# A change to a kernel

A Trainium2 kernel in raw Bass. Each change is traced through the code before it is run; then its result is given, and at the end why.

## The inputs

The reference program's inputs, by name, type and shape:

~~~text
L0_attn_x: float32 [2, 1024, 256]
L0_attn_norm_w: float32 [256]
L0_attn_norm_b: float32 [256]
L0_attn_x_proj_w: float32 [256, 256]
L0_attn_dt_proj_w: float32 [256, 128]
L0_attn_dt_proj_b: float32 [256]
L0_attn_A_log: float32 [256, 64]
L0_attn_D_param: float32 [256]
L0_attn_out_proj_w: float32 [256, 256]
L0_ffn_gate_w: float32 [64, 256]
L0_ffn_gate_bias: float32 [64]
L0_ffn_w_up_shared: float32 [256, 512]
L0_ffn_w_down_shared: float32 [512, 256]
L0_ffn_w1_experts: float32 [64, 256, 128]
L0_ffn_w2_experts: float32 [64, 128, 256]
~~~

## The kernel

This version passes the check below. Parts that the changes do not touch are left out, as marked.

~~~python
import numpy as np
import concourse.bass as bass
from concourse import mybir
from contextlib import ExitStack
P = 128
T = 2048
NBATCH = 2
L = T // NBATCH
D = 256
N = 64
RANK = 128
PERIOD = 64
EXPERTS, TOPK, GROUPS, TOPG = 64, 6, 8, 4
INTER, SHARED = 128, 512
SCALE = 2.5
EPS = 1e-5
BIG = 1e30
TT = T // P
BLK = 8
CH = D // BLK
PAIRS = CH // 2
SL = NBATCH * PAIRS
GRP = 8
PRE = 1
NPRE = PRE * SL
LATE = (BLK - 1) * SL + 3
MPI = 15
MBUF = 3
NPAIR = MPI * (BLK - 1 - PRE)
NMT = 2 * NPAIR
NXT = NMT + 4
DLEAD, GLEAD = 2, 3
YSTEP = (0, 3, 6, 8, 10, 12, 14, 16, 16)
assert LATE == (BLK - 1) * SL + GLEAD and NMT >= (T * TOPK + EXPERTS * (P - 1)) // P
PARTS = 3
PLOAD = 16 * (2 * PARTS + 1)
RING = 12
def state_space_and_experts(nc, x, xprojT, dtT, vecs, A_l, outT, gateT, gbias, w_up, w_down, w_exp, out):
    f32, bf16 = mybir.dt.float32, mybir.dt.bfloat16
    i32, u32 = mybir.dt.int32, mybir.dt.uint32
    ALU, ACT, AX = mybir.AluOpType, mybir.ActivationFunctionType, mybir.AxisListType
    ctx = ExitStack()
    with ctx:
        def sb(name, shape, dt=f32):
            return ctx.enter_context(nc.sbuf_tensor(name, shape, dt))
        def sem(name):
            return ctx.enter_context(nc.semaphore(name))
        parts_d = nc.dram_tensor("parts_d", (2, PARTS, D + CH, T), bf16, kind="Internal").ap()
        xg_d = nc.dram_tensor("xg_d", (NXT * P, D), f32, kind="Internal").ap()
        xs_d = nc.dram_tensor("xs_d", (T, D), f32, kind="Internal").ap()
        yg_d = nc.dram_tensor("yg_d", (NMT * P, D), f32, kind="Internal").ap()
        ys_d = nc.dram_tensor("ys_d", (D, NBATCH, L), f32, kind="Internal").ap()
        map_d = nc.dram_tensor("map_d", (2 * P, 1), u32, kind="Internal").ap()
        X = sb("X", [P, TT, D])
        XN = sb("XN", [P, TT, D])
# ... lines 56 to 61 left out
        Aneg = sb("Aneg", [P, P + PAIRS])
        Acur = sb("Acur", [P, NBATCH, PAIRS])
        B2 = sb("B2", [P, T])
        CB = sb("CB", [P, NBATCH, PERIOD, 32])
        H = sb("H", [P, 2 * GRP, L])
        U = sb("U", [P, 4, L])
        GS = sb("GS", [P, 2, L])
        PD = sb("PD", [PARTS * CH, NBATCH, L], bf16)
        PG = sb("PG", [PARTS * CH, NBATCH, L], bf16)
        sel = sb("sel", [PARTS * CH, PAIRS, P], bf16)
        YS = sb("YS", [P, 2, P])
        XG = sb("XG", [P, MBUF, 2, D])
        WE = sb("WE", [P, MBUF, 2, 2 * INTER + D])
        W1 = WE[:, :, :, 0:2 * INTER].rearrange("p a u (k i) -> p a u k i", k=2)
        W2 = WE[:, :, :, 2 * INTER:]
        XT = sb("XT", [P, 2, 2, P])
        RL = sb("RL", [P, 2, P])
        AS = sb("AS", [P, 2, P])
        YO = sb("YO", [P, MBUF, 2, D])
        ps = ctx.enter_context(nc.psum_tensor("ps", [P, 8, 512], f32))
# ... lines 82 to 90 left out
        dtg = H[:, 11:13, :]
# ... lines 92 to 95 left out
        wup = WE[:, 0, :, :]
# ... lines 97 to 105 left out
        OH = [H[:, 8 + k // 2, k % 2 * 512:(k % 2 + 1) * 512].bitcast(bf16) for k in range(TOPK)]
# ... lines 107 to 130 left out
        xs_stored = sem("xs_stored")
        zeros_stored = sem("zeros_stored")
        zero_set = sem("zero_set")
        consts = sem("consts")
# ... lines 135 to 153 left out
        parts_stored = sem("parts_stored")
# ... lines 155 to 162 left out
        pchain = sem("pchain")
        aneg_ready = sem("aneg_ready")
        dt_bcast = sem("dt_bcast")
        g_bcast = sem("g_bcast")
        a_ready = sem("a_ready")
        g_used = sem("g_used")
        u_pool = sem("u_pool")
        scan_done = sem("scan_done")
# ... lines 171 to 173 left out
        moe_xT = sem("moe_xT")
        moe_L1 = sem("moe_L1")
        moe_relu = sem("moe_relu")
        moe_sq = sem("moe_sq")
        moe_L2 = sem("moe_L2")
        moe_out = sem("moe_out")
# ... lines 180 to 187 left out
        s_parts = [sem(f"parts_loaded{b}") for b in range(2)]
        s_ys = [sem(f"y_stored{b}") for b in range(2)]
        s_mx = [sem(f"moe_loaded{b}") for b in range(MBUF)]
        s_mo = [sem(f"moe_stored{b}") for b in range(MBUF)]
# ... lines 192 to 194 left out
        def row(n):
            return WE[:, n % RING // 4, n % 4 // 2, n % 2 * D:(n % 2 + 1) * D]
        def at_least_0(value):
            return max(value, 0) if isinstance(value, int) else value
        def vector_tile(i):
            return i < NPRE or i >= LATE or i % 4 == 3
        def on_gpsimd(it, c):
            return not vector_tile(it * SL + c) if isinstance(it, int) else c % 4 != 3
        def by_gpsimd(it, c):
            if isinstance(it, int):
                return sum(not vector_tile(i) for i in range(it * SL + c))
            return (it - PRE) * (SL // 4 * 3) + c // 4 * 3 + min(c % 4, 3)
        def gs_slot(it, c):
            return by_gpsimd(it if isinstance(it, int) else PRE, c) % 2
        def two_g(it, c):
            return isinstance(it, int) and (it * SL + c < NPRE or it * SL + c >= LATE)
        def a_tile(c):
            return ps[:, 2 * (c % 2):2 * (c % 2) + 2, :].rearrange("p a c -> p (a c)")
        def beyond(it, c):
            return isinstance(it, int) and it * SL + c >= BLK * SL
        block = ctx.enter_context(nc.Block())
        JOBS = ([("xnT", q, "act") for q in range(8)] + [("logit", q, "act") for q in range(2)]
# ... lines 217 to 219 left out
        JN = {(k, q): n for n, (k, q, _) in enumerate(JOBS)}
        def job_bank(n):
            return n % 8 if n < 32 else 2 + (n - 32) % 6
        assert JN["dpre", 3] == 25 and JN["dt", 0] == 32
        SH_CUT = (14, 28, 2 * TT)
        STORED = [0, 6, 12, 24]
        def evac_no(n):
            return sum(1 for _, _, c in JOBS[:n + 1] if c == JOBS[n][2])
        @block.sync
        def _(sp):
# ... lines 230 to 253 left out
            def load_parts(block_no, b):
                sp.dma_start(Acur[:, b, :], Aneg[:, bass.ds(block_no * PAIRS, PAIRS)]).then_inc(s_parts[b], 16)
                for kind, dst in ((0, PD), (1, PG)):
                    for a in range(PARTS):
                        sp.dma_start(dst[a * CH:(a + 1) * CH, b, :],
                                     parts_d[kind, a, bass.ds(block_no * CH, CH), b * L:(b + 1) * L])\
                            .then_inc(s_parts[b], 16)
            for q in range(4):
# ... lines 262 to 265 left out
                if q == 2:
                    sp.wait_ge(parts_stored, 16 * STORED[2])
                    sp.wait_ge(aneg_ready, 2)
                    load_parts(0, 0)
                for kind in range(2):
                    sp.wait_ge(split_ready, 2 * q + kind + 1)
                    for a in range(PARTS):
                        src = (prt[:, kind, :] if a == 2 else prt3[:, 2 * kind + a, :])
                        sp.dma_start(parts_d[kind, a, h * P:(h + 1) * P, b * L:(b + 1) * L], src)\
                            .then_inc(parts_stored, 16)
                        if h == 1:
                            sp.dma_start(parts_d[kind, a, D:D + CH, b * L:(b + 1) * L], src[0:CH, :])\
                                .then_inc(parts_stored, 16)
            sp.wait_ge(parts_stored, 16 * (24 + 12))
            def load_expert(m, par):
                sp.dma_start(XG[:, par, :, :],
                             xg_d[bass.ds(m * 2 * P, 2 * P), :].rearrange("(u p) d -> p u d", p=P))\
                    .then_inc(s_mx[par], 16)
                for u in range(2):
                    e = sp.value_load(emap[0:1, bass.ds(m * 2 + u, 1)], min_val=0, max_val=EXPERTS - 1)
                    sp.dma_start(WE[:, par, u, :],
                                 w_exp[bass.ds(e, 1)].rearrange("e p n -> (e p) n")).then_inc(s_mx[par], 16)
            def store_group(F, blk, s):
                par = s // GRP % 2
                sp.wait_ge(y_evac, F + 1)
                b, half = (s // PAIRS), (s // GRP) % 2
                for d2 in range(2):
                    dst = ys_d.rearrange("(k w g q) b (r c) -> k w b q r g c", k=BLK, w=2, q=2, r=PERIOD)
                    dst = dst[bass.ds(blk, 1), half, b, d2].rearrange("k r g c -> (k r) g c")
                    src = YS[d2:P - 1 + d2:2, par, :].rearrange("r (g c) -> r g c", g=GRP)
                    sp.dma_start(dst, src).then_inc(s_ys[par], 16)
            def body(it, moe):
                for s in range(SL):
                    if s % PAIRS == 0:
                        if not beyond(it, s + PAIRS):
                            sp.wait_ge(scan_done, it * SL + s)
                            load_parts(it + s // PAIRS, 1 - s // PAIRS)
                    j = s // 2
                    if moe and s % 2 == 0 and j < MPI:
                        m = (it - PRE) * MPI + j
                        sp.wait_ge(moe_L2, m + 1)
                        load_expert(m + 2, (j + 2) % MBUF)
                    if s % GRP == GRP - 1:
                        F = it * 4 + s // GRP - 1
                        if not (isinstance(F, int) and F < 0):
                            ps_, pblk = ((s - GRP), it) if s >= GRP else (s - GRP + SL, it - 1)
                            store_group(F, pblk, ps_)
                    if moe and s % 2 == 1 and 1 <= j <= MPI:
                        sp.wait_ge(moe_out, (it - PRE) * MPI + j + 2)
                        sp.dma_start(yg_d[bass.ds(((it - PRE) * MPI + j - 1) * 2 * P, 2 * P), :]
                                     .rearrange("(u p) d -> p u d", p=P),
                                     YO[:, (j - 1) % MBUF, :, :]).then_inc(s_mo[(j - 1) % MBUF], 16)
# ... lines 318 to 345 left out
            sp.wait_ge(s_parts[0], PLOAD * BLK)
        @block.gpsimd
        def _(pool):
# ... lines 349 to 354 left out
            pool.wait_ge(pchain, 2)
            for a in range(PARTS):
                pool.wait_ge(consts, a + 1)
                v = sel[a * CH:(a + 1) * CH, :, :].rearrange("p j (h n) -> p j h n", h=2)
                nc.gpsimd.affine_select(out=v, in_=v, compare_op=ALU.not_equal, fill=1.0, base=0,
                                        pattern=[[-2, PAIRS], [-1, 2], [0, N]], channel_multiplier=1)\
                    .then_inc(consts, 1)
            pool.wait_ge(consts, 4)
# ... lines 363 to 381 left out
            def scatter(k, t):
                pool.indirect_dma_start(xg_d, bass.IndirectOffsetOnAxis(ap=slot[:, k, t:t + 1].bitcast(u32), axis=0),
                                        XN[:, t, :], None).then_inc(scattered, 16)
            def body(it):
                for s in range(SL):
                    c = s + GLEAD
                    if not beyond(it, c) and on_gpsimd(it, c):
                        pool.wait_ge(g_used, 2 * (it * SL + c) + 2)
                        pool.wait_ge(scan_done, it * SL + c - 3)
                        b = c // PAIRS % NBATCH
                        nc.gpsimd.tensor_tensor(U[:, c % 4, :], GS[:, gs_slot(it, c), :], B2[:, b * L:(b + 1) * L],
                                                ALU.mult).then_inc(u_pool, 1)
            def add_shared(first, last):
                for t in range(first, last):
                    pool.wait_ge(sh_copied, t + 1)
                    nc.gpsimd.tensor_tensor(X[:, t, :], shared_out[t % 2], X[:, t, :], ALU.add).then_inc(sh_ready, 1)
# ... lines 398 to 422 left out
        def _(act):
# ... lines 424 to 471 left out
            def decay(it, c):
                b, pair = c // PAIRS % NBATCH, c % PAIRS
                if pair == 0:
                    act.wait_ge(s_parts[b], (it + c // SL + 1) * PLOAD)
                act.wait_ge(dt_bcast, it * SL + c + 1)
                nc.scalar.activation(a_tile(c), a_tile(c), ACT.Exp, scale=Acur[:, b, pair:pair + 1]).then_inc(a_ready, 1)
            def copy_g(it, c, k):
                act.wait_ge(g_bcast, 2 * (it * SL + c) + k + 1)
                if k == 0:
                    act.wait_ge(u_pool, by_gpsimd(it, c) + 1)
                nc.scalar.copy(GS[:, gs_slot(it, c), 512 * k:512 * k + 512], ps[:, 4, :]).then_inc(g_used, 1)
            def evac_group(F, par):
                if isinstance(F, int) and F < 0:
                    return
                act.wait_ge(y_filled, F + 1)
                act.wait_ge(s_ys[par], at_least_0((F - par) * 16))
                nc.scalar.copy(YS[:, par, :], ps[:, 7, 0:P]).then_inc(y_evac, 1)
            def body(it, moe):
                for s in range(SL):
                    j, c = s // 2, s + GLEAD
                    m = (it - PRE) * MPI + j
                    if not beyond(it, s + DLEAD):
                        decay(it, s + DLEAD)
                    if moe and s % 2 == 0 and j < MPI:
                        act.wait_ge(moe_T, m + 1)
                        nc.scalar.copy(XT[:, :, :, :].rearrange("p u k t -> p (u k t)"), ps[:, 6, :]).then_inc(moe_xT, 1)
                    if moe and s % 2 == 1 and j < MPI:
                        act.wait_ge(moe_L1, m + 1)
                        nc.scalar.activation(RL[:, :, :], ps[:, 5, 0:2 * P].rearrange("p (u t) -> p u t", u=2), ACT.Relu)\
                            .then_inc(moe_relu, 1)
                    copies = not beyond(it, c) and on_gpsimd(it, c)
                    if copies:
                        copy_g(it, c, 0)
                    if moe and s % 2 == 0 and 1 <= j <= MPI:
                        act.wait_ge(moe_L2, m + 1)
                        act.wait_ge(s_mo[(j - 1) % MBUF], (it - PRE) * (16 * MPI // MBUF) + (j - 1) // MBUF * 16 + 16)
                        nc.scalar.copy(YO[:, (j - 1) % MBUF, :, :].rearrange("p u d -> p (u d)"), ps[:, 6, :])\
                            .then_inc(moe_out, 1)
                    if copies:
                        copy_g(it, c, 1)
                    if s % GRP == GRP - 1:
                        evac_group(it * 4 + s // GRP - 1, (s // GRP - 1) % 2)
# ... lines 514 to 522 left out
        def _(dve):
            count = [0]
            def link(ins):
                count[0] += 1
                ins.then_inc(chain, 1)
                dve.wait_ge(chain, count[0])
            V = nc.vector
# ... lines 530 to 555 left out
            dve.wait_ge(consts, 9)
# ... lines 557 to 663 left out
            for q in range(4):
# ... lines 665 to 678 left out
                V.tensor_tensor(dtg[:, 1, :], dtg[:, 0, :], xn2T[:, h, b * L:(b + 1) * L], ALU.mult)\
# ... lines 680 to 692 left out
            def product(it, c):
                b, i = c // PAIRS % NBATCH, it * SL + c
                dve.wait_ge(scan_done, at_least_0(i - 3))
                if two_g(it, c):
                    dve.wait_ge(g_bcast, 2 * i + 2)
                    V.tensor_tensor(U[:, c % 4, :].rearrange("p (a c) -> p a c", a=2), ps[:, 4:6, :],
                                    B2[:, b * L:(b + 1) * L].rearrange("p (a c) -> p a c", a=2), ALU.mult)\
                        .then_inc(g_used, 2)
                else:
                    for k in range(2):
                        dve.wait_ge(g_bcast, 2 * i + k + 1)
                        V.tensor_tensor(U[:, c % 4, 512 * k:512 * k + 512], ps[:, 4, :],
                                        B2[:, b * L + 512 * k:b * L + 512 * k + 512], ALU.mult).then_inc(g_used, 1)
            def scan(it, s):
                i = it * SL + s
                if isinstance(it, int) and i == GRP:
                    dve.wait_ge(parts_stored, 16 * (24 + 12))
                if s % GRP == 0:
                    dve.wait_ge(y_filled, at_least_0(it * 4 + s // GRP - 1))
                if on_gpsimd(it, s):
                    dve.wait_ge(u_pool, by_gpsimd(it, s) + 3)
                else:
                    dve.wait_ge(g_used, 2 * i + 2)
                dve.wait_ge(a_ready, i + 1)
                V.tensor_tensor_scan(H[:, (s // GRP % 2) * GRP + s % GRP, :],
                                     a_tile(s), U[:, s % 4, :], 0.0, ALU.mult, ALU.add).then_inc(scan_done, 1)
            def body(it, moe):
                for s in range(SL):
                    scan(it, s)
                    j, c = s // 2, s + GLEAD
                    if moe and s % 2 == 0 and 1 <= j <= MPI:
                        dve.wait_ge(moe_relu, (it - PRE) * MPI + j)
                        V.tensor_tensor(AS[:, :, :], RL[:, :, :], ps[:, 5, 0:2 * P].rearrange("p (u t) -> p u t", u=2),
                                        ALU.mult).then_inc(moe_sq, 1)
                    if not beyond(it, c) and not on_gpsimd(it, c):
                        product(it, c)
                    if isinstance(it, int) and it == BLK - 1 and s >= 1:
                        for n in range(TT * TOPK * (s - 1) // (SL - 1), TT * TOPK * s // (SL - 1)):
                            combine(n)
            def combine(n):
                t, k = n // TOPK, n % TOPK
                dve.wait_ge(s_g[n % RING], 16 * (n // RING + 1))
                if n:
                    dve.wait_ge(comb, n)
                else:
                    dve.wait_ge(x_again, 16)
                V.scalar_tensor_tensor(XN[:, t, :], row(n), wn[:, t, k:k + 1], XN[:, t, :], ALU.mult, ALU.add)\
                    .then_inc(comb, 1)
            for c in range(GLEAD):
                product(0, c)
# ... lines 743 to 764 left out
        def _(pe):
# ... lines 766 to 786 left out
            for n, (kind, q, _) in enumerate(JOBS):
# ... lines 788 to 835 left out
                else:
                    if q == 0:
                        pe.wait_ge(oh_ready, TOPK)
                        pe.wait_ge(consts, 9)
# ... lines 840 to 845 left out
            def y_rows(F, s, first, last):
                b = s // PAIRS
                hb = H[:, (s // GRP % 2) * GRP:(s // GRP % 2) * GRP + GRP, :]\
                    .rearrange("p g (c r) -> p g c r", r=PERIOD)
                if first == 0:
                    pe.wait_ge(scan_done, (F + 1) * GRP)
                    pe.wait_ge(y_evac, F)
                for i in range(first, last):
                    for j in range(4):
                        o = ps[32 * j:32 * j + 32, 7, 0:P].rearrange("p (g c) -> p g c", g=GRP)
                        ins = mm(o, CB[:, b, 16 * j + i, :], hb[:, :, :, 16 * j + i], start=(i == 0), stop=(i == 15))
                if last == 16:
                    ins.then_inc(y_filled, 1)
            def bcast_dt(it, c):
                b, pair = c // PAIRS % NBATCH, c % PAIRS
                if pair == 0:
                    pe.wait_ge(s_parts[b], (it + c // SL + 1) * PLOAD)
                pe.wait_ge(scan_done, at_least_0(it * SL + c - 1))
                for k in range(2):
                    ins = mm(ps[:, 2 * (c % 2) + k, :], sel[:, pair, :], PD[:, b, 512 * k:512 * k + 512],
                             start=True, stop=True)
                ins.then_inc(dt_bcast, 1)
            def bcast_g(it, c, halves):
                b, pair = c // PAIRS % NBATCH, c % PAIRS
                if pair == 0 and halves[0] == 0:
                    pe.wait_ge(s_parts[b], (it + c // SL + 1) * PLOAD)
                if isinstance(it, int) and it * SL + c == LATE:
                    pe.wait_ge(moe_sq, NPAIR)
                for k in halves:
                    if k == 0 or not two_g(it, c):
                        pe.wait_ge(g_used, 2 * (it * SL + c) + k)
                    mm(ps[:, 4 + k if two_g(it, c) else 4, :], sel[:, pair, :], PG[:, b, 512 * k:512 * k + 512],
                       start=True, stop=True).then_inc(g_bcast, 1)
            def body(it, moe):
                for s in range(SL):
                    j, c = s // 2, s + GLEAD
                    m = (it - PRE) * MPI + j
                    par = j % MBUF
                    if not beyond(it, s + DLEAD):
                        bcast_dt(it, s + DLEAD)
                    if moe and s % 2 == 0 and j < MPI:
                        pe.wait_ge(s_mx[par], (m - par) * 16 + 48)
                        pe.wait_ge(moe_out, m + 1)
                        for n in range(4):
                            ins = nc.tensor.transpose(ps[:, 6, n * P:(n + 1) * P],
                                                      XG[:, par, n // 2, n % 2 * P:(n % 2 + 1) * P], ident[:, :])
                        ins.then_inc(moe_T, 1)
                    if moe and s % 2 == 1 and j < MPI:
                        pe.wait_ge(moe_xT, m + 1)
                        for u in range(2):
                            for k in range(2):
                                ins = mm(ps[:, 5, u * P:(u + 1) * P], W1[:, par, u, k, :], XT[:, u, k, :],
                                         start=(k == 0), stop=(k == 1))
                        ins.then_inc(moe_L1, 1)
                    F = it * 4 + s // GRP - 1
                    if not (isinstance(F, int) and F < 0) and s % GRP < GRP - 1:
                        y_rows(F, (s // GRP * GRP - GRP) % SL, YSTEP[s % GRP], YSTEP[s % GRP + 1])
                    if not beyond(it, c):
                        bcast_g(it, c, (0, 1) if two_g(it, c) else (0,))
                    if moe and s % 2 == 0 and 1 <= j <= MPI:
                        pe.wait_ge(moe_sq, m)
                        if j < MPI:
                            pe.wait_ge(moe_xT, m + 1)
                        for u in range(2):
                            ins = mm(ps[:, 6, u * D:(u + 1) * D], AS[:, u, :], W2[:, (j - 1) % MBUF, u, :],
                                     start=True, stop=True)
                        ins.then_inc(moe_L2, 1)
                    if not beyond(it, c) and not two_g(it, c):
                        bcast_g(it, c, (1,))
            for c in range(GLEAD):
                bcast_g(0, c, (0, 1))
            for c in range(DLEAD):
                bcast_dt(0, c)
            for it in range(PRE):
# ... lines 920 to 924 left out
            pe.wait_ge(g_used, 2 * BLK * SL)
# ... lines 926 to 934 left out
def kernel(**inputs):
# ... lines 936 to 940 left out
    def rows(m):
        return m.reshape(2, P, -1).transpose(1, 0, 2)
# ... lines 943 to 958 left out
    args = [nc.dram_tensor(k, v.shape, mybir.dt.from_np(v.dtype), kind="ExternalInput").ap() for k, v in arrays.items()]
    args.append(nc.dram_tensor("out_dram", (T, D), mybir.dt.float32, kind="ExternalOutput").ap())
# ... lines 961 to 964 left out
~~~

## The check

Each version is built for the chip and then run in the instruction-level simulator with its race detector on. The run must end, and the outputs must be finite and agree with the reference within bounds. A version can fail by a data race, a semaphore race, a deadlock, NaN or inf, wrong values, a read of memory that it has not written, or a refusal by the build. The simulator fills memory that was never written with NaN and refuses most reads of bytes that still belong to an earlier tile.

## Change 1, to the kernel above

~~~diff
--- before.py
+++ after.py
@@ -23,17 +23,22 @@
 GRP = 8
 PRE = 1
 NPRE = PRE * SL
-LATE = (BLK - 1) * SL + 3
+LATE = (BLK - 1) * SL + 8
+COMB = 9
 MPI = 15
 MBUF = 3
 NPAIR = MPI * (BLK - 1 - PRE)
 NMT = 2 * NPAIR
 NXT = NMT + 4
-DLEAD, GLEAD = 2, 3
+DLEAD, GLEAD, ULEAD = 2, 4, 3
+SUB = 4
+NPK = 4
+NGS = 6
+GSLEAD = 8
 YSTEP = (0, 3, 6, 8, 10, 12, 14, 16, 16)
-assert LATE == (BLK - 1) * SL + GLEAD and NMT >= (T * TOPK + EXPERTS * (P - 1)) // P
+assert LATE == (BLK - 1) * SL + GSLEAD and NMT >= (T * TOPK + EXPERTS * (P - 1)) // P
 PARTS = 3
-PLOAD = 16 * (2 * PARTS + 1)
+ROWS = PARTS * 2 * SUB
 RING = 12
 def state_space_and_experts(nc, x, xprojT, dtT, vecs, A_l, outT, gateT, gbias, w_up, w_down, w_exp, out):
     f32, bf16 = mybir.dt.float32, mybir.dt.bfloat16
@@ -45,10 +50,11 @@
             return ctx.enter_context(nc.sbuf_tensor(name, shape, dt))
         def sem(name):
             return ctx.enter_context(nc.semaphore(name))
-        parts_d = nc.dram_tensor("parts_d", (2, PARTS, D + CH, T), bf16, kind="Internal").ap()
+        parts_d = nc.dram_tensor("parts_d", (2, PARTS, D, T), bf16, kind="Internal").ap()
         xg_d = nc.dram_tensor("xg_d", (NXT * P, D), f32, kind="Internal").ap()
         xs_d = nc.dram_tensor("xs_d", (T, D), f32, kind="Internal").ap()
         yg_d = nc.dram_tensor("yg_d", (NMT * P, D), f32, kind="Internal").ap()
+        g_d = nc.dram_tensor("g_d", (D, NBATCH, L), f32, kind="Internal").ap()
         ys_d = nc.dram_tensor("ys_d", (D, NBATCH, L), f32, kind="Internal").ap()
         map_d = nc.dram_tensor("map_d", (2 * P, 1), u32, kind="Internal").ap()
         X = sb("X", [P, TT, D])
@@ -66,9 +72,8 @@
         H = sb("H", [P, 2 * GRP, L])
         U = sb("U", [P, 4, L])
         GS = sb("GS", [P, 2, L])
-        PD = sb("PD", [PARTS * CH, NBATCH, L], bf16)
-        PG = sb("PG", [PARTS * CH, NBATCH, L], bf16)
-        sel = sb("sel", [PARTS * CH, PAIRS, P], bf16)
+        PK = sb("PK", [P, NPK, 512], bf16)
+        sel = sb("sel", [P, SUB, P], bf16)
         YS = sb("YS", [P, 2, P])
         XG = sb("XG", [P, MBUF, 2, D])
         WE = sb("WE", [P, MBUF, 2, 2 * INTER + D])
@@ -93,6 +98,7 @@
         prt = H[:, 15, :].bitcast(bf16).rearrange("p (a t) -> p a t", a=2)
         XN2 = H[:, 8:12, :].rearrange("p a (b c) -> p (a b) c", c=D)
         prt3 = GS[:, :, :].rearrange("p a t -> p (a t)").bitcast(bf16).rearrange("p (a t) -> p a t", a=4)
+        gslot = [X[:, 4 * n:4 * n + 4, :].rearrange("p a d -> p (a d)") for n in range(4)] + [GS[:, 0, :], GS[:, 1, :]]
         wup = WE[:, 0, :, :]
         wdn = WE[:, 1, :, :].rearrange("p u (k m) -> p (u k) m", k=2)
         hid = [WE[:, 2, 0, :], WE[:, 2, 1, :], XG[:, 0, :, :].rearrange("p u d -> p (u d)"),
@@ -185,7 +191,11 @@
         fin_free = sem("fin_free")
         comb = sem("comb")
         out_ready = sem("out_ready")
-        s_parts = [sem(f"parts_loaded{b}") for b in range(2)]
+        s_acur = [sem(f"decay_rates_loaded{b}") for b in range(2)]
+        s_pk = [sem(f"parts_loaded{n}") for n in range(NPK)]
+        s_gs = [sem(f"g_rows_loaded{n}") for n in range(NGS)]
+        g_stored = sem("g_stored")
+        sel_ready = sem("sel_ready")
         s_ys = [sem(f"y_stored{b}") for b in range(2)]
         s_mx = [sem(f"moe_loaded{b}") for b in range(MBUF)]
         s_mo = [sem(f"moe_stored{b}") for b in range(MBUF)]
@@ -204,10 +214,16 @@
             if isinstance(it, int):
                 return sum(not vector_tile(i) for i in range(it * SL + c))
             return (it - PRE) * (SL // 4 * 3) + c // 4 * 3 + min(c % 4, 3)
+        def by_vector(it, c):
+            if isinstance(it, int):
+                return sum(vector_tile(i) for i in range(it * SL + c))
+            return NPRE + (it - PRE) * (SL // 4) + c // 4
         def gs_slot(it, c):
-            return by_gpsimd(it if isinstance(it, int) else PRE, c) % 2
+            return by_gpsimd(it if isinstance(it, int) else PRE, c) % NGS
         def two_g(it, c):
             return isinstance(it, int) and (it * SL + c < NPRE or it * SL + c >= LATE)
+        def half_g(it, c):
+            return not two_g(it, c) and not on_gpsimd(it, c)
         def a_tile(c):
             return ps[:, 2 * (c % 2):2 * (c % 2) + 2, :].rearrange("p a c -> p (a c)")
         def beyond(it, c):
@@ -222,7 +238,7 @@
             return n % 8 if n < 32 else 2 + (n - 32) % 6
         assert JN["dpre", 3] == 25 and JN["dt", 0] == 32
         SH_CUT = (14, 28, 2 * TT)
-        STORED = [0, 6, 12, 24]
+        STORED = [0, 6, 12, 18]
         def evac_no(n):
             return sum(1 for _, _, c in JOBS[:n + 1] if c == JOBS[n][2])
         @block.sync
@@ -251,13 +267,21 @@
             sp.wait_ge(map_stored, 32)
             sp.dma_start(emap[:, :], map_d.rearrange("a b -> b a")).then_inc(map_loaded, 16)
             sp.wait_ge(map_loaded, 16)
-            def load_parts(block_no, b):
-                sp.dma_start(Acur[:, b, :], Aneg[:, bass.ds(block_no * PAIRS, PAIRS)]).then_inc(s_parts[b], 16)
-                for kind, dst in ((0, PD), (1, PG)):
-                    for a in range(PARTS):
-                        sp.dma_start(dst[a * CH:(a + 1) * CH, b, :],
-                                     parts_d[kind, a, bass.ds(block_no * CH, CH), b * L:(b + 1) * L])\
-                            .then_inc(s_parts[b], 16)
+            def load_rates(block_no, b):
+                sp.dma_start(Acur[:, b, :], Aneg[:, bass.ds(block_no * PAIRS, PAIRS)]).then_inc(s_acur[b], 16)
+            def load_sub(block_no, q):
+                b, ch = q // (PAIRS // SUB), q % (PAIRS // SUB) * 2 * SUB
+                for g in range(4):
+                    t0 = b * L + 512 * (g % 2)
+                    sp.dma_start(PK[32 * g:32 * g + ROWS, q % NPK, :],
+                                 parts_d[g // 2, :, bass.ds(block_no * CH + ch, 2 * SUB), t0:t0 + 512])\
+                        .then_inc(s_pk[q % NPK], 16)
+            def load_g(block_no, c, slot_no):
+                b, pair = c // PAIRS % NBATCH, c % PAIRS
+                for d2 in (1, 0):
+                    sp.dma_start(gslot[slot_no][d2 * N:(d2 + 1) * N, :],
+                                 g_d[bass.ds(block_no * CH + 2 * pair + d2, 1), b, :].broadcast_to((N, L)))\
+                        .then_inc(s_gs[slot_no], 16)
             for q in range(4):
                 h, b = q // 2, q % 2
                 if q == 3:
@@ -266,17 +290,20 @@
                 if q == 2:
                     sp.wait_ge(parts_stored, 16 * STORED[2])
                     sp.wait_ge(aneg_ready, 2)
-                    load_parts(0, 0)
+                    load_rates(0, 0)
+                    for n in range(NPK - 1):
+                        load_sub(0, n)
                 for kind in range(2):
                     sp.wait_ge(split_ready, 2 * q + kind + 1)
                     for a in range(PARTS):
                         src = (prt[:, kind, :] if a == 2 else prt3[:, 2 * kind + a, :])
                         sp.dma_start(parts_d[kind, a, h * P:(h + 1) * P, b * L:(b + 1) * L], src)\
                             .then_inc(parts_stored, 16)
-                        if h == 1:
-                            sp.dma_start(parts_d[kind, a, D:D + CH, b * L:(b + 1) * L], src[0:CH, :])\
-                                .then_inc(parts_stored, 16)
-            sp.wait_ge(parts_stored, 16 * (24 + 12))
+                    if kind == 1:
+                        sp.dma_start(g_d[h * P:(h + 1) * P, b, :], dtg[:, 1, :]).then_inc(g_stored, 16)
+            sp.wait_ge(parts_stored, 16 * 24)
+            sp.wait_ge(g_stored, 16 * 4)
+            sp.wait_ge(xs_stored, 16)
             def load_expert(m, par):
                 sp.dma_start(XG[:, par, :, :],
                              xg_d[bass.ds(m * 2 * P, 2 * P), :].rearrange("(u p) d -> p u d", p=P))\
@@ -299,22 +326,36 @@
                     if s % PAIRS == 0:
                         if not beyond(it, s + PAIRS):
                             sp.wait_ge(scan_done, it * SL + s)
-                            load_parts(it + s // PAIRS, 1 - s // PAIRS)
-                    j = s // 2
-                    if moe and s % 2 == 0 and j < MPI:
-                        m = (it - PRE) * MPI + j
-                        sp.wait_ge(moe_L2, m + 1)
-                        load_expert(m + 2, (j + 2) % MBUF)
+                            load_rates(it + s // PAIRS, 1 - s // PAIRS)
+                    if s % SUB == 0:
+                        q = s // SUB + NPK - 1
+                        if not beyond(it, q * SUB):
+                            sp.wait_ge(dt_bcast, at_least_0(it * SL + (q - NPK + 1) * SUB))
+                            load_sub(it + q // (SL // SUB), q % (SL // SUB))
+                    c = s + GSLEAD
+                    if not beyond(it, c) and on_gpsimd(it, c):
+                        n = by_gpsimd(it, c)
+                        sp.wait_ge(xs_stored, 16)
+                        if not isinstance(n, int) or n >= NGS:
+                            sp.wait_ge(u_pool, n - (NGS - 3))
+                        load_g(it + c // SL, c % SL, gs_slot(it, c))
                     if s % GRP == GRP - 1:
                         F = it * 4 + s // GRP - 1
                         if not (isinstance(F, int) and F < 0):
                             ps_, pblk = ((s - GRP), it) if s >= GRP else (s - GRP + SL, it - 1)
                             store_group(F, pblk, ps_)
-                    if moe and s % 2 == 1 and 1 <= j <= MPI:
-                        sp.wait_ge(moe_out, (it - PRE) * MPI + j + 2)
-                        sp.dma_start(yg_d[bass.ds(((it - PRE) * MPI + j - 1) * 2 * P, 2 * P), :]
-                                     .rearrange("(u p) d -> p u d", p=P),
-                                     YO[:, (j - 1) % MBUF, :, :]).then_inc(s_mo[(j - 1) % MBUF], 16)
+                    if moe:
+                        j = (s - 1) // 2
+                        if s % 2 == 1 and j < MPI:
+                            m = (it - PRE) * MPI + j
+                            sp.wait_ge(moe_L2, m + 1)
+                            load_expert(m + 2, (j + 2) % MBUF)
+                        j = s // 2 - 2 if s % 2 == 0 else MPI - 1 if s == SL - 1 else -1
+                        if j >= 0:
+                            m = (it - PRE) * MPI + j
+                            sp.wait_ge(moe_out, m + 3)
+                            sp.dma_start(yg_d[bass.ds(m * 2 * P, 2 * P), :].rearrange("(u p) d -> p u d", p=P),
+                                         YO[:, j % MBUF, :, :]).then_inc(s_mo[j % MBUF], 16)
             for it in range(PRE):
                 body(it, False)
             sp.wait_ge(scattered, 16 * TT * TOPK)
@@ -343,7 +384,6 @@
             for par in range(MBUF):
                 sp.wait_ge(s_mo[par], 16 * (NPAIR // MBUF + 1))
                 sp.wait_ge(s_mx[par], 48 * len(range(par, NPAIR + MBUF - 1, MBUF)))
-            sp.wait_ge(s_parts[0], PLOAD * BLK)
         @block.gpsimd
         def _(pool):
             nc.gpsimd.memset(CB[:, :, :, :], 0.0).then_inc(zero_set, 1)
@@ -352,14 +392,6 @@
             pool.wait_ge(pchain, 1)
             nc.gpsimd.affine_select(out=ident[:, :], in_=ident[:, :], compare_op=ALU.not_equal, fill=1.0,
                                     base=0, pattern=[[-1, P]], channel_multiplier=1).then_inc(consts, 1)
-            pool.wait_ge(pchain, 2)
-            for a in range(PARTS):
-                pool.wait_ge(consts, a + 1)
-                v = sel[a * CH:(a + 1) * CH, :, :].rearrange("p j (h n) -> p j h n", h=2)
-                nc.gpsimd.affine_select(out=v, in_=v, compare_op=ALU.not_equal, fill=1.0, base=0,
-                                        pattern=[[-2, PAIRS], [-1, 2], [0, N]], channel_multiplier=1)\
-                    .then_inc(consts, 1)
-            pool.wait_ge(consts, 4)
             nc.gpsimd.memset(tri, 1.0).then_inc(pchain, 1)
             nc.gpsimd.memset(ltri, 1.0).then_inc(pchain, 1)
             nc.gpsimd.memset(onesb, 1.0).then_inc(consts, 1)
@@ -379,6 +411,15 @@
                 .then_inc(consts, 1)
             nc.gpsimd.affine_select(out=ltri, in_=ltri, compare_op=ALU.is_gt, fill=0.0, base=0,
                                     pattern=[[1, P]], channel_multiplier=-1).then_inc(consts, 1)
+            pool.wait_ge(consts, 6)
+            for a in range(PARTS):
+                for g in range(4):
+                    pool.wait_ge(sel_ready, 4 * a + g)
+                    v = sel[32 * g:32 * g + 32, :, :].rearrange("p j (h n) -> p j h n", h=2)
+                    nc.gpsimd.affine_select(out=v, in_=v, compare_op=ALU.not_equal, fill=1.0, base=-2 * SUB * a,
+                                            pattern=[[-2, SUB], [-1, 2], [0, N]], channel_multiplier=1)\
+                        .then_inc(sel_ready, 1)
+            pool.wait_ge(sel_ready, 4 * PARTS)
             def scatter(k, t):
                 pool.indirect_dma_start(xg_d, bass.IndirectOffsetOnAxis(ap=slot[:, k, t:t + 1].bitcast(u32), axis=0),
                                         XN[:, t, :], None).then_inc(scattered, 16)
@@ -386,10 +427,10 @@
                 for s in range(SL):
                     c = s + GLEAD
                     if not beyond(it, c) and on_gpsimd(it, c):
-                        pool.wait_ge(g_used, 2 * (it * SL + c) + 2)
+                        pool.wait_ge(s_gs[gs_slot(it, c)], (by_gpsimd(it, c) - gs_slot(it, c)) * 32 // NGS + 32)
                         pool.wait_ge(scan_done, it * SL + c - 3)
                         b = c // PAIRS % NBATCH
-                        nc.gpsimd.tensor_tensor(U[:, c % 4, :], GS[:, gs_slot(it, c), :], B2[:, b * L:(b + 1) * L],
+                        nc.gpsimd.tensor_tensor(U[:, c % 4, :], gslot[gs_slot(it, c)], B2[:, b * L:(b + 1) * L],
                                                 ALU.mult).then_inc(u_pool, 1)
             def add_shared(first, last):
                 for t in range(first, last):
@@ -472,14 +513,9 @@
             def decay(it, c):
                 b, pair = c // PAIRS % NBATCH, c % PAIRS
                 if pair == 0:
-                    act.wait_ge(s_parts[b], (it + c // SL + 1) * PLOAD)
+                    act.wait_ge(s_acur[b], (it + c // SL + 1) * 16)
                 act.wait_ge(dt_bcast, it * SL + c + 1)
                 nc.scalar.activation(a_tile(c), a_tile(c), ACT.Exp, scale=Acur[:, b, pair:pair + 1]).then_inc(a_ready, 1)
-            def copy_g(it, c, k):
-                act.wait_ge(g_bcast, 2 * (it * SL + c) + k + 1)
-                if k == 0:
-                    act.wait_ge(u_pool, by_gpsimd(it, c) + 1)
-                nc.scalar.copy(GS[:, gs_slot(it, c), 512 * k:512 * k + 512], ps[:, 4, :]).then_inc(g_used, 1)
             def evac_group(F, par):
                 if isinstance(F, int) and F < 0:
                     return
@@ -488,27 +524,25 @@
                 nc.scalar.copy(YS[:, par, :], ps[:, 7, 0:P]).then_inc(y_evac, 1)
             def body(it, moe):
                 for s in range(SL):
-                    j, c = s // 2, s + GLEAD
-                    m = (it - PRE) * MPI + j
                     if not beyond(it, s + DLEAD):
                         decay(it, s + DLEAD)
+                    j = s // 2
+                    m = (it - PRE) * MPI + j
+                    if moe and s % 2 == 0 and 1 <= j <= MPI:
+                        act.wait_ge(moe_L1, m)
+                        nc.scalar.activation(RL[:, :, :], ps[:, 4, 0:2 * P].rearrange("p (u t) -> p u t", u=2), ACT.Relu)\
+                            .then_inc(moe_relu, 1)
+                        act.wait_ge(moe_relu, m)
+                        act.wait_ge(moe_L2, m)
+                        nc.scalar.activation(AS[:, :, :], RL[:, :, :], ACT.Square).then_inc(moe_sq, 1)
                     if moe and s % 2 == 0 and j < MPI:
                         act.wait_ge(moe_T, m + 1)
                         nc.scalar.copy(XT[:, :, :, :].rearrange("p u k t -> p (u k t)"), ps[:, 6, :]).then_inc(moe_xT, 1)
-                    if moe and s % 2 == 1 and j < MPI:
-                        act.wait_ge(moe_L1, m + 1)
-                        nc.scalar.activation(RL[:, :, :], ps[:, 5, 0:2 * P].rearrange("p (u t) -> p u t", u=2), ACT.Relu)\
-                            .then_inc(moe_relu, 1)
-                    copies = not beyond(it, c) and on_gpsimd(it, c)
-                    if copies:
-                        copy_g(it, c, 0)
-                    if moe and s % 2 == 0 and 1 <= j <= MPI:
+                    if moe and s % 2 == 1 and 1 <= j <= MPI:
                         act.wait_ge(moe_L2, m + 1)
                         act.wait_ge(s_mo[(j - 1) % MBUF], (it - PRE) * (16 * MPI // MBUF) + (j - 1) // MBUF * 16 + 16)
                         nc.scalar.copy(YO[:, (j - 1) % MBUF, :, :].rearrange("p u d -> p (u d)"), ps[:, 6, :])\
                             .then_inc(moe_out, 1)
-                    if copies:
-                        copy_g(it, c, 1)
                     if s % GRP == GRP - 1:
                         evac_group(it * 4 + s // GRP - 1, (s // GRP - 1) % 2)
             for c in range(DLEAD):
@@ -553,7 +587,7 @@
             layernorm(XN, XN2, 1)
             dve.wait_ge(act_evac, evac_no(JN["logit", 1]))
             dve.wait_ge(bias_in, 16)
-            dve.wait_ge(consts, 9)
+            dve.wait_ge(consts, 6)
             t8 = lambda a: a.rearrange("p (g e) -> p g e", e=8)
             t64 = lambda a: a.rearrange("p (t e) -> p t e", e=EXPERTS)
             g1, g2, g3, gs, pen = (small[:, 128 * n:128 * n + 128] for n in range(5))
@@ -676,6 +710,7 @@
                 link(V.tensor_tensor(l_t, l_t, u_t, ALU.subtract))
                 V.scalar_tensor_tensor(dtg[:, 0, :], z_t, 0.0, l_t, ALU.max, ALU.add).then_inc(dt_ready_p, 1)
                 dve.wait_ge(dt_ready_p, 2 * q + 1)
+                dve.wait_ge(g_stored, 16 * q)
                 V.tensor_tensor(dtg[:, 1, :], dtg[:, 0, :], xn2T[:, h, b * L:(b + 1) * L], ALU.mult)\
                     .then_inc(dt_ready_p, 1)
                 for kind in range(2):
@@ -690,44 +725,40 @@
                         .then_inc(split_ready, 1)
             dve.wait_ge(split_ready, 8)
             dve.wait_ge(slots_ready, 1)
-            def product(it, c):
-                b, i = c // PAIRS % NBATCH, it * SL + c
-                dve.wait_ge(scan_done, at_least_0(i - 3))
+            def product(it, c, k):
+                b, v = c // PAIRS % NBATCH, by_vector(it, c)
                 if two_g(it, c):
-                    dve.wait_ge(g_bcast, 2 * i + 2)
+                    dve.wait_ge(g_bcast, 2 * v + 2)
                     V.tensor_tensor(U[:, c % 4, :].rearrange("p (a c) -> p a c", a=2), ps[:, 4:6, :],
                                     B2[:, b * L:(b + 1) * L].rearrange("p (a c) -> p a c", a=2), ALU.mult)\
                         .then_inc(g_used, 2)
                 else:
-                    for k in range(2):
-                        dve.wait_ge(g_bcast, 2 * i + k + 1)
-                        V.tensor_tensor(U[:, c % 4, 512 * k:512 * k + 512], ps[:, 4, :],
-                                        B2[:, b * L + 512 * k:b * L + 512 * k + 512], ALU.mult).then_inc(g_used, 1)
+                    dve.wait_ge(g_bcast, 2 * v + k + 1)
+                    V.tensor_tensor(U[:, c % 4, 512 * k:512 * k + 512], ps[:, 5, :],
+                                    B2[:, b * L + 512 * k:b * L + 512 * k + 512], ALU.mult).then_inc(g_used, 1)
             def scan(it, s):
                 i = it * SL + s
                 if isinstance(it, int) and i == GRP:
-                    dve.wait_ge(parts_stored, 16 * (24 + 12))
+                    dve.wait_ge(parts_stored, 16 * 24)
+                    dve.wait_ge(g_stored, 16 * 4)
                 if s % GRP == 0:
                     dve.wait_ge(y_filled, at_least_0(it * 4 + s // GRP - 1))
                 if on_gpsimd(it, s):
                     dve.wait_ge(u_pool, by_gpsimd(it, s) + 3)
                 else:
-                    dve.wait_ge(g_used, 2 * i + 2)
+                    dve.wait_ge(g_used, 2 * by_vector(it, s) + 2)
                 dve.wait_ge(a_ready, i + 1)
                 V.tensor_tensor_scan(H[:, (s // GRP % 2) * GRP + s % GRP, :],
                                      a_tile(s), U[:, s % 4, :], 0.0, ALU.mult, ALU.add).then_inc(scan_done, 1)
             def body(it, moe):
                 for s in range(SL):
                     scan(it, s)
-                    j, c = s // 2, s + GLEAD
-                    if moe and s % 2 == 0 and 1 <= j <= MPI:
-                        dve.wait_ge(moe_relu, (it - PRE) * MPI + j)
-                        V.tensor_tensor(AS[:, :, :], RL[:, :, :], ps[:, 5, 0:2 * P].rearrange("p (u t) -> p u t", u=2),
-                                        ALU.mult).then_inc(moe_sq, 1)
-                    if not beyond(it, c) and not on_gpsimd(it, c):
-                        product(it, c)
-                    if isinstance(it, int) and it == BLK - 1 and s >= 1:
-                        for n in range(TT * TOPK * (s - 1) // (SL - 1), TT * TOPK * s // (SL - 1)):
+                    if not beyond(it, s + ULEAD) and not on_gpsimd(it, s + ULEAD):
+                        product(it, s + ULEAD, 0)
+                    if not beyond(it, s + ULEAD - 1) and half_g(it, s + ULEAD - 1):
+                        product(it, s + ULEAD - 1, 1)
+                    if isinstance(it, int) and it == BLK - 1 and s >= COMB:
+                        for n in range(TT * TOPK * (s - COMB) // (SL - COMB), TT * TOPK * (s - COMB + 1) // (SL - COMB)):
                             combine(n)
             def combine(n):
                 t, k = n // TOPK, n % TOPK
@@ -738,8 +769,8 @@
                     dve.wait_ge(x_again, 16)
                 V.scalar_tensor_tensor(XN[:, t, :], row(n), wn[:, t, k:k + 1], XN[:, t, :], ALU.mult, ALU.add)\
                     .then_inc(comb, 1)
-            for c in range(GLEAD):
-                product(0, c)
+            for c in range(ULEAD):
+                product(0, c, 0)
             for it in range(PRE):
                 body(it, False)
             with dve.Fori(PRE, BLK - 1) as it:
@@ -836,7 +867,7 @@
                 else:
                     if q == 0:
                         pe.wait_ge(oh_ready, TOPK)
-                        pe.wait_ge(consts, 9)
+                        pe.wait_ge(consts, 6)
                     for k in range(TOPK):
                         ins = mm(bank, ltri if q < 2 else onesb, OH[k][:, 512 * (q % 2):512 * (q % 2) + 512],
                                  start=(k == 0), stop=(k == TOPK - 1))
@@ -856,73 +887,78 @@
                         ins = mm(o, CB[:, b, 16 * j + i, :], hb[:, :, :, 16 * j + i], start=(i == 0), stop=(i == 15))
                 if last == 16:
                     ins.then_inc(y_filled, 1)
+            def parts_for(it, c):
+                q = c // SUB
+                pe.wait_ge(s_pk[q % NPK], (it * (SL // SUB // NPK) + q // NPK + 1) * 64)
+            def spread(g, c, bank):
+                return mm(ps[:, bank, :], sel[32 * g:32 * g + ROWS, c % SUB, :],
+                          PK[32 * g:32 * g + ROWS, c // SUB % NPK, :], start=True, stop=True)
             def bcast_dt(it, c):
-                b, pair = c // PAIRS % NBATCH, c % PAIRS
-                if pair == 0:
-                    pe.wait_ge(s_parts[b], (it + c // SL + 1) * PLOAD)
+                parts_for(it, c)
                 pe.wait_ge(scan_done, at_least_0(it * SL + c - 1))
-                for k in range(2):
-                    ins = mm(ps[:, 2 * (c % 2) + k, :], sel[:, pair, :], PD[:, b, 512 * k:512 * k + 512],
-                             start=True, stop=True)
-                ins.then_inc(dt_bcast, 1)
-            def bcast_g(it, c, halves):
-                b, pair = c // PAIRS % NBATCH, c % PAIRS
-                if pair == 0 and halves[0] == 0:
-                    pe.wait_ge(s_parts[b], (it + c // SL + 1) * PLOAD)
+                spread(0, c, 2 * (c % 2))
+                spread(1, c, 2 * (c % 2) + 1).then_inc(dt_bcast, 1)
+            def bcast_g(it, c, k):
+                v = by_vector(it, c)
+                parts_for(it, c)
                 if isinstance(it, int) and it * SL + c == LATE:
-                    pe.wait_ge(moe_sq, NPAIR)
-                for k in halves:
-                    if k == 0 or not two_g(it, c):
-                        pe.wait_ge(g_used, 2 * (it * SL + c) + k)
-                    mm(ps[:, 4 + k if two_g(it, c) else 4, :], sel[:, pair, :], PG[:, b, 512 * k:512 * k + 512],
-                       start=True, stop=True).then_inc(g_bcast, 1)
+                    pe.wait_ge(moe_relu, NPAIR)
+                if two_g(it, c):
+                    pe.wait_ge(g_used, 2 * v)
+                    spread(2, c, 4)
+                    spread(3, c, 5).then_inc(g_bcast, 2)
+                else:
+                    pe.wait_ge(g_used, 2 * v + k)
+                    spread(2 + k, c, 5).then_inc(g_bcast, 1)
             def body(it, moe):
                 for s in range(SL):
-                    j, c = s // 2, s + GLEAD
+                    j = s // 2
                     m = (it - PRE) * MPI + j
                     par = j % MBUF
                     if not beyond(it, s + DLEAD):
                         bcast_dt(it, s + DLEAD)
+                    if moe and s % 2 == 0 and 1 <= j <= MPI:
+                        pe.wait_ge(moe_xT, m)
+                        pe.wait_ge(moe_relu, at_least_0(m - 1))
+                        for u in range(2):
+                            for k in range(2):
+                                ins = mm(ps[:, 4, u * P:(u + 1) * P], W1[:, (j - 1) % MBUF, u, k, :], XT[:, u, k, :],
+                                         start=(k == 0), stop=(k == 1))
+                        ins.then_inc(moe_L1, 1)
+                    if moe and s % 2 == 1 and 1 <= j <= MPI:
+                        pe.wait_ge(moe_sq, m)
+                        pe.wait_ge(moe_xT, m + (j < MPI))
+                        for u in range(2):
+                            ins = mm(ps[:, 6, u * D:(u + 1) * D], AS[:, u, :], W2[:, (j - 1) % MBUF, u, :],
+                                     start=True, stop=True)
+                        ins.then_inc(moe_L2, 1)
+                    F = it * 4 + s // GRP - 1
+                    if not (isinstance(F, int) and F < 0) and s % GRP < GRP - 1:
+                        y_rows(F, (s // GRP * GRP - GRP) % SL, YSTEP[s % GRP], YSTEP[s % GRP + 1])
                     if moe and s % 2 == 0 and j < MPI:
                         pe.wait_ge(s_mx[par], (m - par) * 16 + 48)
-                        pe.wait_ge(moe_out, m + 1)
+                        pe.wait_ge(moe_out, m + 1 + (j == 0))
                         for n in range(4):
                             ins = nc.tensor.transpose(ps[:, 6, n * P:(n + 1) * P],
                                                       XG[:, par, n // 2, n % 2 * P:(n % 2 + 1) * P], ident[:, :])
                         ins.then_inc(moe_T, 1)
-                    if moe and s % 2 == 1 and j < MPI:
-                        pe.wait_ge(moe_xT, m + 1)
-                        for u in range(2):
-                            for k in range(2):
-                                ins = mm(ps[:, 5, u * P:(u + 1) * P], W1[:, par, u, k, :], XT[:, u, k, :],
-                                         start=(k == 0), stop=(k == 1))
-                        ins.then_inc(moe_L1, 1)
-                    F = it * 4 + s // GRP - 1
-                    if not (isinstance(F, int) and F < 0) and s % GRP < GRP - 1:
-                        y_rows(F, (s // GRP * GRP - GRP) % SL, YSTEP[s % GRP], YSTEP[s % GRP + 1])
-                    if not beyond(it, c):
-                        bcast_g(it, c, (0, 1) if two_g(it, c) else (0,))
-                    if moe and s % 2 == 0 and 1 <= j <= MPI:
-                        pe.wait_ge(moe_sq, m)
-                        if j < MPI:
-                            pe.wait_ge(moe_xT, m + 1)
-                        for u in range(2):
-                            ins = mm(ps[:, 6, u * D:(u + 1) * D], AS[:, u, :], W2[:, (j - 1) % MBUF, u, :],
-                                     start=True, stop=True)
-                        ins.then_inc(moe_L2, 1)
-                    if not beyond(it, c) and not two_g(it, c):
-                        bcast_g(it, c, (1,))
-            for c in range(GLEAD):
-                bcast_g(0, c, (0, 1))
+                    if not beyond(it, s + GLEAD) and not on_gpsimd(it, s + GLEAD):
+                        bcast_g(it, s + GLEAD, 0)
+                    if not beyond(it, s + GLEAD - 1) and half_g(it, s + GLEAD - 1):
+                        bcast_g(it, s + GLEAD - 1, 1)
+            pe.wait_ge(sel_ready, 12)
+            bcast_g(0, 0, 0)
             for c in range(DLEAD):
                 bcast_dt(0, c)
+            for c in range(1, GLEAD):
+                bcast_g(0, c, 0)
             for it in range(PRE):
                 body(it, False)
             with pe.Fori(PRE, BLK - 1) as it:
                 body(it, True)
             body(BLK - 1, False)
             y_rows(BLK * 4 - 1, SL - GRP, 0, 16)
-            pe.wait_ge(g_used, 2 * BLK * SL)
+            pe.wait_ge(g_used, 2 * by_vector(BLK, 0))
             pe.wait_ge(wend_in, 16)
             pe.wait_ge(z2_ready, 4)
             for t in range(TT):
~~~

### Trace

1. Hunks in order.
- Constants: LATE moves to (BLK-1)*SL+8 = 232 with SL = 32. ULEAD, SUB, NPK, NGS, GSLEAD and COMB are new; ROWS = 24.
- DRAM: parts_d loses its CH extra rows, and g_d is added.
- SBUF: PD and PG become PK [P,4,512]; sel is [P,4,P]. gslot puts four slots in X and two in GS.
- Semaphores: s_acur, s_pk, s_gs, g_stored and sel_ready.
- SP: load_rates, load_sub, load_g, retimed expert loads and yg stores.
- GpSimd: sel is built after the masks; U comes from gslot.
- ScalarE: copy_g goes; Relu reads bank 4; Square fills AS.
- VectorE: product is split in halves on bank 5 and counted by by_vector; combine starts at s = 9.
- PE: spread, bcast_g per half, and reordered expert matmuls.

2. PK layout. load_sub writes partitions 32g..32g+23 from `parts_d[g // 2, :, ds(block_no*CH+ch, 8), t0:t0+512]`, so row a*8+r holds part a of channel r. sel must be 1 where the row minus 8a equals 2j+h. The affine expression is p - 8a - 2j - h, with `base=-2 * SUB * a`, and p counts from the start of each view, so it matches. Rows 24..31 are not used by `sel[32*g:32*g+ROWS]`. Matmul operands start at 0, 32, 64 and 96 with K = 24, which are legal row tiles. The group's DMA has a 3-dim source (3,8,512) against a destination of [24,512]; the element counts agree, and the destination's partitions are dim 0.

3. Row tiles and banks. Different row tiles of one tiling mode may not write one PSUM bank and quadrant together. Half 0 (row 64) and half 1 (row 96) both use bank 5, but half 1 waits `g_used >= 2v+1`, which VectorE posts after reading half 0. Bank 2*(c%2) is always group 0. Bank 4 moves from spread(2) to experts with `moe_L1` only after the startup products; this is taken up below.

4. sel's zero fill. The `pool.wait_ge(consts, 6)` hunk needs the count without the three sel increments. The old waits were consts 9 with three sel increments; 9 - 3 = 6. Removing wait pchain 2 drops the old order after sel's memset; its setter lies partly in left-out lines. In the printed lines, the old waits pchain 1 then 2 suggest ident and sel memsets, then tri and ltri. Any later pchain wait, still printed only in part, covers the higher counts. sel_ready orders each affine_select; PE waits 12.

5. PK slots. Preload fills q = 0,1,2; body s = 0 loads q = 3, s = 4 loads q = 4 into slot 0 after `dt_bcast >= 4`. But g also reads slot 0: tiles 0..3. Are g reads of slot 0 finished when dt_bcast reaches 4? dt for tile 3 issues on PE at s = 1. g for tiles 1..3 is issued before the bodies; tile 0 before that. MATMULs complete in program order on PE, so dt_bcast 4 follows g for tiles 0..3. In a middle block, tile 11 mod 4 = 3 (c%4 == 3 is the VectorE tile): half 0 issues at s = 7, half 1 at s = 8, and dt of tile 11 at s = 9. Load at s with (q-NPK+1)*SUB = s waits dt_bcast >= it*32+s, meaning tiles up to s-1, issued at body s-3. The slot being overwritten is q%4 = (s/4+3)%4, last used by sub s/4-1, tiles s-4..s-1. The g half 1 of tile s-1 issues at body s-4 (GLEAD-1 = 3), before dt of s-1 at body s-3. Both are covered.

6. s_pk counts. Each load gives 4*16 = 64; slot n is loaded twice per block (8 subs, NPK 4). parts_for waits (it*2 + q//4 + 1)*64. For c = 32, q = 8, giving it*2+3, which is right. Two loads of one slot are never in flight together: the second waits on dt_bcast, which follows parts_for. At the end, beyond stops loads at it = 7.

7. parts_d ordering. Preloads run after STORED[2] = 12 stores, i.e. q = 0,1 (2*3*2 = 12), channels 0..127 of both batches. Subs 0..2 use block 0, batch 0, so they are covered. Removed padding: load_sub reaches block_no = it+1 <= 7 because of beyond; inside the Fori, it <= 6. load_rates likewise. Bounds hold. STORED[3] = 18 is the count after q = 2. Semaphore 24 total matches.

8. g_d. It is stored from `dtg[:, 1, :]` after split_ready 2q+2, which VectorE posts after the product. H index 12 is overwritten by q+1 only after `g_stored >= 16*q`. For q = 0 that is 0. Scan 8+ writes H[8..15] and waits g_stored 64 at i == 8. OH occupies H[8..10], elsewhere. load_g comes after SP waits 64. No cycle: SP issues store q after split 2q+2, which VectorE reaches without waiting for store q.

9. gslot in X. Slots 0..3 cover X tiles 0..15, all of X. X is stored to xs_d and SP waits `xs_stored 16` before load_g. Whether xs_stored covers all of X, and who reads X later, is partly left out; x_again reloads. add_shared writes X[:, t] after sh_copied, and reads it. When does it run? If the shared output is added to X before xs_d is stored, the store follows sh_ready and all is consistent. x_again loads XN, since combine accumulates into XN with x_again. XN is the scatter source, so that also fits. Slot 0 first load is at LATE-like first GpSimd tile: i = 32, loaded at it = 0, s = 24.

10. load_g recurrence. by_gpsimd per block 24, divisible by 6, so slots repeat with symbolic it. n waits `u_pool >= n - 3`. Pool's `u_pool` for n-6 gives count n-5 relative plus a base: u_pool already has increments? scan waits `by_gpsimd + 3` for tile n, so three earlier increments exist in left-out lines, and tile n-6 done means n-6+1+3 = n-2. The wait is n-3... `n - (NGS - 3)` = n - 3, which corresponds to tile index n-3-3 = n-6 minus one: the count n-3 is reached when tile n-7 has finished, as tile k brings the count to k+4. Is the base really 3? Old copy_g waited u_pool >= by_gpsimd+1 before overwriting a two-slot GS: tile n-2 completes at n-2+1+base = n-1+base; n+1 requires base = 2. scan: tile n completes at n+1+base = n+3 with base 2. So the base is 2, and tile n-6 completes at n-3. The step above is corrected: it matches exactly.

11. Does the first GpSimd use of GS slots 4, 5 conflict with prt3? prt3's stores are parts_stored, and SP waited for all 24. Then s_gs: each load 32; the wait is (n-slot)*32//6+32 = (n//6)*32+32, exact. Symbolic n-slot: by_gpsimd(it,c)-gs_slot, with 24*(it-1) divisible by 6; `(…)*32 // NGS` is exact. DMAs of one slot are serialised by u_pool. GpSimd reads GS through s_gs, so the removed g_used wait is replaced.

12. GpSimd tiles in the last block: i from 224 to 231 with i%4 != 3, so 6 tiles. Load at it = 6 uses symbolic c up to s+8 = 39; for c >= 32, c%4 != 3 and by_gpsimd symbolic gives it-1 times 24 + c//4*3, consistent with 224..231. two_g tiles start at 232. Numeric it = 0, c = 32..39 also agree: by_gpsimd(0,39) = 6. vector tile 35 gives by_vector 32 then; symbolic 32+(it-1)*8+c//4 at it = 1, c = 3 is 32. Equal. Total u_pool order holds.

13. Vector products. Preamble: products 0..2; body s: product s+3 half 0, then s+2 half 1 if half_g. PE: half 0 of s+4, then half 1 of s+3. For tile 35: PE half 0 at i = 31, half 1 at i = 32; VectorE half 0 at i = 32, half 1 at i = 33, scan at 35. product(i) half 0 issues at body i-3, after scan i-3 issued, while scan i-4 preceded that; VectorE is strict FIFO. Its write to U[i%4] follows scan i-4's read, with scan i-3 between. Previously the wait named the semaphore, i-3, meaning scan i-4 done. Does anything else imply it? scan i-3 waits a_ready i-2: decay of tile i-3, after bcast_dt i-3, which waits `scan_done >= i-4`, i.e. scans up to i-5. That falls one short of scan i-4. For `half_g` tiles, g_bcast for i waits g_used of the previous vector tile, giving no newer scan. So no semaphore proves scan i-4 done; only VectorE order does. The Trainium skill says VectorE executes in strict FIFO, and the relaxed ordering hazard that it measured is read-after-write; the write here comes after an earlier read, two instructions later. Is this accepted by the detector? `combine` needs comb for read-after-write. The old wait is also needed by U's Pool writers, which retain theirs. U written by Pool (i-4) then by VectorE: scan i-4 waited u_pool, on VectorE's queue, so that is ordered.

14. Cross-engine U: Pool tile c waits scan_done c-3, so scan c-4 done, and any VectorE product for c-4 was consumed by it.

15. PSUM banks 4 and 5. In the Fori, vector products use bank 5 and experts bank 4. First moe_L1 is at it = 1, s = 2, after bcast_g(tile 35, half 0) waited g_used 64, meaning all startup two_g reads are finished (PE order). At LATE, `moe_relu >= NPAIR` clears bank 4, and bank 5's last half tile 231 is guarded by g_used 2v. Relu reads bank 4 once; Square reads RL in SBUF. L1 for m waits moe_relu m-1, fine.

16. Expert counters. In body it, s = 2j: L1 for m-1 (0-based), waits moe_xT m. Relu waits L1 m. AS Square waits moe_L2 m: the previous L2 count. Is there a base on moe_L2? Old load_expert waited moe_L2 m+1 before overwriting slot (m+2)%3 = (m-1)%3, read by L2 of pair m-1, and old YO waits moe_L2 m+1 for pair m-1 (0-based), so pair k brings the count to k+2: base 1. Square for pair m-1 needs pair m-2's L2 done: count m. Good. moe_out: old transpose waited m+1 at j, before YO copy of pair m-1 in that s; pair m-2 gives base+m-1 = m+1, so base 2.

17. New PE order at s odd: L2 of pair m-1 waits moe_sq m, moe_xT m+(j<15). XT copy for m posts moe_xT m+1 after transposes at s = 2j. Transpose at j waits moe_out m+1 (pair m-2 evacuated), then at j = 0, m+2: pair m-1 evacuated, since it was done at s = 31 of the previous block. At j = 1, m+1 requires pair m-2, the previous block's last... m-1 = j 0 is not yet multiplied; correct. Bank 6 sequence: T(m), XT copy, L2(m-1), YO copy, T(m+1) waits moe_out m+2 = pair m-1. Good. XT overwrite: ScalarE's XT copy waits moe_T m+1, and PE's L1 for m-1 precedes the transposes in PE order, so it has read XT.
For j = 15, s = 30: L1 of pair 14; s = 31: L2, YO. Good.

18. ScalarE cycle: at s = 2j, Relu waits L1 from PE at s = 2j, before which PE issued dt. Square waits moe_L2 m, from PE s = 2j-1. XT waits moe_T, whose PE wait is moe_out m+1 from ScalarE s = 2j-1. No cycle. PE's y_rows waits y_evac F; ScalarE evacuates at s%8 == 7 after YO. At s = 7 PE y_rows ends at s%8 = 6 or earlier. Fine.

19. SP: load_expert at s = 2j+1 waits moe_L2 m+1 (pair m-1), PE s = 2j+1. Store: s = 2j+4 waits moe_out m+3 = pair m done at s = 2j+3. j = 13 at s = 30, j = 14 at s = 31. YO copy waits s_mo for slot, old formula: YO copy of pair k needs store k-3, issued at s = 2j-2, in time. Load of X rows at m+2 has XG slot (m-1)%3, whose transpose precedes. SP blocking: at s it waits u_pool for load_g of tile s+8: n-6, about eight tiles earlier, tile ~s, which Pool computed at body s-4. Timely. dt_bcast s: earlier. In SP s = 31, moe_out of pair 14 comes from ScalarE s = 31, not needing later SP work; expert loads m+1 were already issued. scan 31's needs (load_g, pk, rates) lie ahead. No cycle.

20. load_rates waits scan_done it*32+s, so decays of the other batch are done; decay waits 16 per block. The removed final s_parts wait is harmless: decays consumed every load. s_gs, s_pk likewise.

21. Combine at s = 9..31: n from 0 to 96 covers 23 shares ending 96. Its rows are gathered by GpSimd into WE, gated in left-out lines; WE is used by L2 to the end of the Fori. x_again's destination XN, or X, is unseen; the last GpSimd tile in block 7 is c = 7, read from gslot at body s = 3. VectorE's combine at s = 9 follows scans of those tiles, so any X use after x_again on that side is past. The reload itself, if into X, lies in left-out lines; combine's use of XN points at XN.

22. Weighing. Every printed counter closes by arithmetic. The riskiest access is U[c%4] written by product without its old scan_done wait; it likely passes. Next is gslot in X, closed by `sp.wait_ge(xs_stored, 16)` and the exact `u_pool` count n-3. Remaining doubt rests on left-out code around xs_d and sel's memset. The forecast is a pass.

Verdict before the run: it passes the check (chance of passing: 70 in 100).

### Result

The version deadlocked.

~~~text
DeadlockException: Deadlock detected!
simulate(): machine quiescent with 12 timeline(s) still parked — deadlock:
  Core 0: DVE waits for PE, PE waits for DVE.
  The program has branches, so an instruction said to be still to come may never run.
  Core 0: DVE is stuck at I-4575 (EventSemaphore, just before kernel.py:732): g_bcast (Sem145) is 163 and must be >= 166. PE I-6828 (Matmult, kernel.py:894) would add 2, but comes 1 instruction after I-6827, where PE is stuck; 24 more instructions would add to it.
  Core 0: PE is stuck at I-6827 (Matmult, kernel.py:894): g_used (Sem147) is 163 and must be >= 164. DVE I-4576 (TensorTensor, kernel.py:732) would add 2, but comes 1 instruction after I-4575, where DVE is stuck; 24 more instructions would add to it.
  Core 0: SP is stuck at I-1769 (DMACopy, kernel.py:323): y_evac (Sem151) is 27 and must be >= 28. ACT I-3494 (TensorCopy, kernel.py:524) would add 1, but comes 4 instructions after I-3487, where ACT is stuck; 4 more instructions would add to it.
  Core 0: PL is stuck at I-2485 
~~~

## Trying a fix

VectorE waits for `g_bcast` 166 and PE for `g_used` 164: these are `2 * v + 2` and `2 * v` at v = 32 + 48 + 2 = 82, tile 232 = `LATE`, the first late `two_g` tile. Both counters read 163, so half 1 of tile 231 (v = 81) was neither spread nor multiplied. At s = 4 of block 7 PE calls `bcast_g` for tile 232 before half 1 of tile 231; at s = 5 VectorE calls `product` in the same wrong order. The added call order in both bodies is the fault: only at 231/232 do two vector tiles meet with a half pending. The repair here finishes the old half first on both engines. Swapping only one side leaves the other blocked. The preamble has only `two_g` tiles. The Pool part of the message is cut.

~~~diff
--- before.py
+++ after.py
@@ -754,8 +754,8 @@
                 for s in range(SL):
                     scan(it, s)
+                    if not beyond(it, s + ULEAD - 1) and half_g(it, s + ULEAD - 1):
+                        product(it, s + ULEAD - 1, 1)
                     if not beyond(it, s + ULEAD) and not on_gpsimd(it, s + ULEAD):
                         product(it, s + ULEAD, 0)
-                    if not beyond(it, s + ULEAD - 1) and half_g(it, s + ULEAD - 1):
-                        product(it, s + ULEAD - 1, 1)
                     if isinstance(it, int) and it == BLK - 1 and s >= COMB:
                         for n in range(TT * TOPK * (s - COMB) // (SL - COMB), TT * TOPK * (s - COMB + 1) // (SL - COMB)):
@@ -943,8 +943,8 @@
                                                       XG[:, par, n // 2, n % 2 * P:(n % 2 + 1) * P], ident[:, :])
                         ins.then_inc(moe_T, 1)
+                    if not beyond(it, s + GLEAD - 1) and half_g(it, s + GLEAD - 1):
+                        bcast_g(it, s + GLEAD - 1, 1)
                     if not beyond(it, s + GLEAD) and not on_gpsimd(it, s + GLEAD):
                         bcast_g(it, s + GLEAD, 0)
-                    if not beyond(it, s + GLEAD - 1) and half_g(it, s + GLEAD - 1):
-                        bcast_g(it, s + GLEAD - 1, 1)
             pe.wait_ge(sel_ready, 12)
             bcast_g(0, 0, 0)
~~~

PE posts `g_bcast` 164 at s = 4. VectorE, after scan 229, whose decay is already issued, posts `g_used` 164; PE then spreads tile 232 and VectorE multiplies it. Elsewhere at most one of the two calls fires per step, so no other order or count changes. The remaining risk is in what the deadlock hid: the combine phase, the final reload and left-out code that uses X or old counts. That leaves a pass likelier than not. Chance of passing: 77 in 100.

The patched version passed the check.

The run confirms the swap on both engines together, in the simulator only; the patched version was not run on a chip. It does not prove either hunk alone, since each single swap was judged only by the code. The patch cures the fault: it adds no wait and keeps every part of the change.

## Why change 1 failed

The deciding rule is in the code: a semaphore wait holds back every later instruction of its own stream. A wait whose increment depends on an instruction queued behind it in that stream can therefore never end, however well the totals agree.

Before the change these lines were protected. Both PE and `product` finished the two halves of a tile before the next tile. A chip would likely hang too (not run).

The trace in hindsight. Step 13 went wrong. It wrote down the order, "PE: half 0 of s+4, then half 1 of s+3", but ran only tile 35, whose VectorE neighbours are four tiles away. It assumed that the pattern held at the boundary.

Step 15 then leaned on the fatal wait as protection: "bank 5's last half tile 231 is guarded by g_used 2v". It never asked which instruction posts the last increment counted, or whether that lay behind the wait. Step 12 had already noted that two_g tiles start at 232. Putting tiles 231 and 232 through both printed loops gives the cycle. Step 22's "Every printed counter closes by arithmetic" checked totals, not the order in which they are reached.

Step 21 also slips: the last GpSimd tile is c = 6, multiplied at s = 2, since 231 belongs to VectorE. Step 8 misplaces an index, harmlessly: pass q+1 waits for `g_stored` 16*(q+1), not 16*q, before it overwrites H index 12. Step 13's "no semaphore proves scan i-4 done" is false too, though harmless: at PE's body step i-4, `bcast_dt` of tile i-2 waits `scan_done` >= i-3 before `bcast_g` of tile i posts the `g_bcast` that `product` awaits.

To carry over. When a change splits a tile's work into halves issued at different loop trips and counts them on one running semaphore, check on each queue that count order equals issue order, above all where two tile modes meet and neighbours become adjacent.
